# A change to a kernel

A Trainium2 kernel in Tile for eight cores. Each change is traced through the code before it is run; then its result is given, and at the end why.

## The inputs

From the reference program:

~~~python
kernel_name = 'mk_cond_seq_d1_seqx_r4_8a4a62'
~~~

The reference program's inputs, by name, type and shape, before any split over the cores:

~~~text
x: bfloat16 [16, 256, 256]
cond_1024: bfloat16 [16, 256]
L0_cond_adaln_mamba_w: bfloat16 [256, 768]
L0_cond_adaln_mamba_b: bfloat16 [768]
L0_cond_adaln_mlp_w: bfloat16 [256, 768]
L0_cond_adaln_mlp_b: bfloat16 [768]
L0_cond_mlp_w1: bfloat16 [256, 512]
L0_cond_mlp_w2: bfloat16 [256, 512]
L0_cond_mlp_w3: bfloat16 [512, 256]
L0_cond_fwd_in_w: bfloat16 [256, 1024]
L0_cond_fwd_xproj_w: bfloat16 [512, 640]
L0_cond_fwd_dt_bias: bfloat16 [512]
L0_cond_fwd_A_log: bfloat16 [512, 64]
L0_cond_fwd_D: bfloat16 [512]
L0_cond_fwd_out_w: bfloat16 [512, 256]
L0_cond_bwd_in_w: bfloat16 [256, 1024]
L0_cond_bwd_xproj_w: bfloat16 [512, 640]
L0_cond_bwd_dt_bias: bfloat16 [512]
L0_cond_bwd_A_log: bfloat16 [512, 64]
L0_cond_bwd_D: bfloat16 [512]
L0_cond_bwd_out_w: bfloat16 [512, 256]
~~~

## The kernel

This version passes the check below.

~~~python
from concourse import mybir
BF = mybir.dt.bfloat16
F32 = mybir.dt.float32
ALU = mybir.AluOpType
ACTF = mybir.ActivationFunctionType
ENG = mybir.EngineType
EPS = 1e-5
PRE = "L0_cond_"
DIRS = ("fwd", "bwd")
T = 512
L = 256
TC = 8
def input_shard_spec():
    ax = ("core_a", "core_b", "hbm")
    return {"x": (ax, None, None), "cond_1024": (ax, None)}
def kernel(tc, ins, outs):
    nc = tc.nc
    W = {k[len(PRE):]: v[:] for k, v in ins.items() if k.startswith(PRE)}
    x, cond, out = ins["x"][:], ins["cond_1024"][:], outs[0][:]
    with tc.sbuf_pool(name="const", bufs=1) as cp:
        IJ = cp.tile([128, 3, 128], BF, name="IJ")
        M16 = cp.tile([128, 16], BF, name="M16")
        maskq = cp.tile([128, 2], F32, name="maskq")
        M64 = cp.tile([128, 64], BF, name="M64")
        ones = cp.tile([1, 128], BF, name="ones")
        nc.gpsimd.memset(IJ[:], 0.0)
        def diag(ap, n, base, step):
            nc.gpsimd.affine_select(out=ap, in_=ap, pattern=[[step, n]], compare_op=ALU.not_equal, fill=1.0, base=base, channel_multiplier=1)
        diag(IJ[:, 0, :], 128, 0, -1)
        diag(IJ[:, 1, 0:64], 64, -63, 1)
        diag(IJ[:, 1, 64:128], 64, -127, 1)
        diag(IJ[:, 2, 64:128], 64, 0, -1)
        diag(IJ[:, 2, 0:64], 64, -64, -1)
        m16f = cp.tile([128, 16], F32, name="m16f")
        nc.vector.tensor_reduce(out=m16f[:], in_=IJ[:, 0, :].rearrange("p (l j) -> p j l", j=16), axis=mybir.AxisListType.X, op=ALU.add)
        nc.vector.tensor_copy(out=M16[:], in_=m16f[:])
        nc.vector.tensor_tensor(out=M64[:], in0=IJ[:, 0, 0:64], in1=IJ[:, 0, 64:128], op=ALU.add)
        nc.gpsimd.memset(maskq[:], 0.0)
        for l in range(4):
            nc.gpsimd.memset(maskq[32 * l:32 * l + 32, l % 2:l % 2 + 1], 1.0)
        nc.gpsimd.memset(ones[:], 1.0)
        mhalf = cp.tile([128, 4], F32, name="mhalf")
        nc.gpsimd.memset(mhalf[:], -0.5)
        xt = cp.tile([128, 4, 256], BF, name="xt")
        ow, dD = {}, {}
        xs, sz, dtX, Ut, Ax, dcb, yg, ysb, CT, bc = {}, {}, {}, {}, {}, {}, {}, {}, {}, {}
        for d in DIRS:
            xs[d] = cp.tile([128, 4, T], BF, name=f"xs_{d}")
            sz[d] = cp.tile([128, 4, T], BF, name=f"sz_{d}")
            dtX[d] = cp.tile([128, 8, L], BF, name=f"dtX_{d}")
            Ut[d] = cp.tile([128, 4, 512], BF, name=f"Ut_{d}")
            Ax[d] = cp.tile([128, 2, 2, 8, 64], BF, name=f"Ax_{d}")
            dcb[d] = cp.tile([128, 4, 128], BF, name=f"dcb_{d}")
            CT[d] = cp.tile([128, L], BF, name=f"CT_{d}")
            bc[d] = cp.tile([128, 4, 128], BF, name=f"bc_{d}")
            ysb[d] = cp.tile([128, 4, 512], BF, name=f"ysb_{d}")
            dD[d] = cp.tile([128, 4, 128], BF, name=f"dD_{d}")
            ow[d] = cp.tile([128, 4, 256], BF, name=f"ow_{d}")
        g1 = cp.tile([128, 256], F32, name="g1")
        g2 = cp.tile([128, 256], F32, name="g2")
        m2 = cp.tile([128, 4, 2], F32, name="m2")
        def layernorm(pool, src, name):
            st = pool.tile([128, 4, 6], F32, name=f"st_{name}")
            mv = pool.tile([128, 4, 2], F32, name=f"mv_{name}")
            rs = pool.tile([128, 4], F32, name=f"rs_{name}")
            xn = pool.tile([128, 4, 256], BF, name=f"xn_{name}")
            for k in range(4):
                nc.vector.bn_stats(out=st[:, k, :], in_=src[:, k, :])
                nc.vector.bn_aggr(out=mv[:, k, :], in_=st[:, k, :])
            nc.vector.tensor_scalar(out=rs[:], in0=mv[:, :, 1], scalar1=EPS, scalar2=None, op0=ALU.add)
            nc.gpsimd.tensor_tensor(out=rs[:], in0=rs[:], in1=mhalf[:], op=ALU.pow)
            for k in range(4):
                nc.vector.tensor_scalar(out=xn[:, k, :], in0=src[:, k, :], scalar1=mv[:, k, 0:1], scalar2=rs[:, k:k + 1], op0=ALU.subtract, op1=ALU.mult)
            return xn
        CH = [1, 2] + [4] * 11 + [TC] * 26
        CT0 = [1 + sum(CH[:c]) for c in range(len(CH))]
        CHUNK = [0] + [c for c, n in enumerate(CH) for _ in range(n)]
        GN = [min(8, 16 // n) for n in CH]
        NB = [32 // g for g in GN]
        END = [sum(NB[:c + 1]) for c in range(len(CH))]
        ORDER = [(c, f, g0, r) for c, n in enumerate(CH) for f in range(2) for g0 in range(0, 8, GN[c]) for r in range(2)]
        Bx, E, A, Y, H, TMP, Cx = {}, {}, {}, {}, {}, {}, {}
        with (
            tc.sbuf_pool(name="early", bufs=1) as ep,
            tc.psum_pool(name="psA", bufs=2) as psA,
            tc.manual_schedule(engines={ENG.PE, ENG.DVE, ENG.Activation, ENG.Pool}),
        ):
            emitted = 0
            def make_B(d, tb, h, lo, hi, eng):
                if lo == 0:
                    Bx[d, tb, h] = ep.tile([128, 32, 64], BF, name=f"Bx_{d}", bufs=2)
                n = hi - lo
                eng.tensor_tensor(out=Bx[d, tb, h][:, lo:hi], in0=bc[d][:, tb, 0:64].unsqueeze(1).to_broadcast([128, n, 64]), in1=M64[:, 32 * h + lo:32 * h + hi].unsqueeze(2).to_broadcast([128, n, 64]), op=ALU.mult)
            def put_C(d, tb, h):
                view = Cx[d, h][:].rearrange("p (t s) -> p t s", s=65)[:, :, 32 * h]
                t0 = tb * 64 + h * 32
                nc.gpsimd.tensor_copy(out=view, in_=CT[d][:, t0:t0 + 32])
            def make_E(d, c, eng):
                e = E[d, c] = ep.tile([128, 8, TC, 16], BF, name=f"E_{d}", bufs=2)
                n, t0 = CH[c], CT0[c]
                eng.tensor_tensor(out=e[:, :, 0:n], in0=dtX[d][:, :, t0:t0 + n].unsqueeze(3).to_broadcast([128, 8, n, 16]), in1=M16[:].unsqueeze(1).unsqueeze(1).to_broadcast([128, 8, n, 16]), op=ALU.mult)
            def bank():
                nonlocal emitted
                if emitted >= len(ORDER):
                    return
                c, f, g0, r = ORDER[emitted]
                emitted += 1
                d, n = DIRS[f], CH[c]
                G = GN[c]
                if g0 == 0 and r == 0:
                    A[d, c] = ep.tile([128, TC, 512], BF, name=f"A_{d}", bufs=3)
                ag = psA.tile([128, 512], F32, name="arg")
                R = slice(r * 64, r * 64 + 64)
                for g in range(G):
                    for q in range(2):
                        for b in range(2):
                            o = ag[b * 64:b * 64 + 64, g * 32 * n:(g + 1) * 32 * n].rearrange("p (t q e) -> p q t e", q=2, e=16)[:, q]
                            nc.tensor.matmul(o, lhsT=Ax[d][R, b, q, g0 + g, :], rhs=E[d, c][R, g0 + g, 0:n, :], start=True, stop=True)
                o = A[d, c][:, 0:n].rearrange("p t (g r e) -> p g t r e", g=8, r=2)[:, g0:g0 + G, :, r, :]
                nc.scalar.activation(out=o, in_=ag[:, 0:G * n * 32].rearrange("p (g t e) -> p g t e", g=G, t=n), func=ACTF.Exp, scale=-1.0)
                if g0 + G == 8 and r == 1 and c + 2 < len(CH):
                    make_E(d, c + 2, nc.gpsimd)
            cb = {}
            adw, inx, inz, xpw, alog, dtb, Dk, adT, adr, hT, dtbf = {}, {}, {}, {}, {}, {}, {}, {}, {}, {}, {}
            for s in ("mamba", "mlp"):
                adw[s] = ep.tile([128, 2, 768], BF, name=f"adw_{s}")
                adT[s] = ep.tile([128, 4], BF, name=f"adT_{s}")
                adr[s] = ep.tile([1, 256], BF, name=f"adr_{s}")
            for d in DIRS:
                inz[d] = ep.tile([128, 2, 512], BF, name=f"inz_{d}")
                xpw[d] = ep.tile([128, 4, 640], BF, name=f"xpw_{d}")
                hT[d] = ep.tile([128, 2, 4, 2, 64], BF, name=f"hT_{d}")
                cb[d] = ep.tile([128, 4], F32, name=f"cb_{d}")
                Dk[d] = ep.tile([128, 4], BF, name=f"Dk_{d}")
            cT = ep.tile([128, 2, 2], BF, name="cT")
            cB = ep.tile([128, 2, 2, 64], BF, name="cB")
            S = ep.tile([128, 2, 2, 128], BF, name="S")
            u, dt = sz, ysb
            def modvec(ps, s, m):
                for c in range(4):
                    o = ps[:, 2 * c:2 * c + 2]
                    for k in range(2):
                        nc.tensor.matmul(o, lhsT=adw[s][:, k, c * 128:(c + 1) * 128], rhs=cT[:, k, :], start=(k == 0), stop=(k == 1))
                pv = ps[:, 0:8].rearrange("p (c b) -> p c b", c=4)
                nc.vector.tensor_tensor(out=m[:], in0=pv, in1=adT[s][:].unsqueeze(2).to_broadcast([128, 4, 2]), op=ALU.add)
                nc.vector.tensor_scalar(out=m[:, 2:4, :], in0=m[:, 2:4, :], scalar1=1.0, scalar2=None, op0=ALU.add)
            def gate(s, g):
                ps = psA.tile([128, 512], F32, name="arg")
                for k in range(2):
                    nc.tensor.matmul(ps[:, :256], lhsT=cB[:, k].rearrange("p b i -> p (b i)"), rhs=adw[s][:, k, 512:768], start=(k == 0), stop=False)
                nc.tensor.matmul(ps[:, :256], lhsT=ones[:], rhs=adr[s][:], start=False, stop=True)
                nc.scalar.activation(out=g[:], in_=ps[:, :256], func=ACTF.Copy)
            def zproj(d, m):
                ps = psA.tile([128, 512], F32, name="arg")
                for k in range(2):
                    nc.tensor.matmul(ps[:], lhsT=inz[d][:, k, m * 128:(m + 1) * 128], rhs=hT[d][:, k].rearrange("p a b t -> p (a b t)"), start=(k == 0), stop=(k == 1))
                nc.scalar.activation(out=sz[d][:, m, :], in_=ps[:], func=ACTF.Silu)
            def permute_rest(d, dg):
                ps = psA.tile([128, 512], F32, name="arg")
                tok = dt[d][:, dg, :].rearrange("p (k b i) -> p k b i", k=4, b=2)
                for jj in range(2):
                    for b in range(2):
                        nc.tensor.matmul(ps[:, jj * 192:(jj + 1) * 192], lhsT=S[:, jj, b, :], rhs=tok[:, 1:4, 1 - b, :], start=(b == 0), stop=(b == 1))
                nc.scalar.activation(out=dtX[d][:, 2 * dg:2 * dg + 2, 64:256], in_=ps[:, 0:384].rearrange("p (g t) -> p g t", g=2), func=ACTF.Copy)
            def c_state(ps, d, lo, hi):
                n = (hi - lo) * 64
                for b in range(2):
                    for k in range(4):
                        nc.tensor.matmul(ps[b * 64:(b + 1) * 64, 0:n], lhsT=xpw[d][:, k, 576:640], rhs=xs[d][:, k, :].rearrange("p (k b i) -> p k b i", k=4, b=2)[:, lo:hi, 1 - b, :], start=(k == 0), stop=(k == 3))
                return CT[d][:, lo * 64:hi * 64], ps[:, 0:n]
            def c_rest(d):
                o, i_ = c_state(psA.tile([128, 512], F32, name="arg"), d, 1, 4)
                nc.scalar.activation(out=o, in_=i_, func=ACTF.Copy)
            def u_tok(ps, d, tb):
                for m in range(4):
                    nc.tensor.matmul(ps[:, m * 128:(m + 1) * 128], lhsT=u[d][:, m, tb * 128:(tb + 1) * 128], rhs=IJ[:, 0, :], start=True, stop=True)
            def u_rest(d, tb):
                ps = psA.tile([128, 512], F32, name="arg")
                u_tok(ps, d, tb)
                nc.scalar.activation(out=Ut[d][:, tb, :], in_=ps[:], func=ACTF.Copy)
            with (
                tc.sbuf_pool(name="pre", bufs=1) as pp,
                tc.psum_pool(name="psP", bufs=6) as ps0,
            ):
                def misc():
                    return ps0.tile([128, 512], F32, name="misc")
                def load(eng, dst, src):
                    eng.dma_start(out=dst, in_=src)
                def kp(w):
                    return w.rearrange("(k p) n -> p k n", p=128)
                c2 = pp.tile([2, 256], BF, name="c2")
                for d in DIRS:
                    inx[d] = pp.tile([128, 2, 512], BF, name=f"inx_{d}")
                    alog[d] = pp.tile([128, 4, 64], BF, name=f"alog_{d}")
                    dtb[d] = pp.tile([128, 4], BF, name=f"dtb_{d}")
                load(nc.scalar, c2[:], cond)
                load(nc.sync, xt[0:64], x[1].rearrange("(k p) d -> p k d", p=64))
                load(nc.scalar, xt[64:128], x[0].rearrange("(k p) d -> p k d", p=64))
                load(nc.sync, adw["mamba"][:], kp(W["adaln_mamba_w"]))
                load(nc.scalar, adT["mamba"][:], W["adaln_mamba_b"][0:512].rearrange("(k p) -> p k", p=128))
                for d in DIRS:
                    load(nc.sync, alog[d][:], kp(W[f"{d}_A_log"]))
                for d in DIRS:
                    load(nc.sync, inx[d][:], kp(W[f"{d}_in_w"][:, 0:512]))
                for d in DIRS:
                    load(nc.scalar, dtb[d][:], W[f"{d}_dt_bias"].rearrange("(k p) -> p k", p=128))
                for d in DIRS:
                    load(nc.sync, xpw[d][:], kp(W[f"{d}_xproj_w"]))
                for d in DIRS:
                    load(nc.sync, inz[d][:], kp(W[f"{d}_in_w"][:, 512:1024]))
                load(nc.sync, adw["mlp"][:], kp(W["adaln_mlp_w"]))
                for s in ("mamba", "mlp"):
                    load(nc.sync, adr[s][:], W[f"adaln_{s}_b"][512:768].unsqueeze(0))
                load(nc.sync, adT["mlp"][:], W["adaln_mlp_b"][0:512].rearrange("(k p) -> p k", p=128))
                for d in DIRS:
                    load(nc.sync, Dk[d][:], W[f"{d}_D"].rearrange("(k p) -> p k", p=128))
                for d in DIRS:
                    load(nc.sync, ow[d][:], kp(W[f"{d}_out_w"]))
                wz = ysb["fwd"][:, 0, :]
                nc.vector.memset(wz, 0.0)
                def warm(n, cols=512):
                    ps = misc()
                    for _ in range(n):
                        nc.tensor.matmul(ps[:, 0:cols], lhsT=wz[:, 0:128], rhs=wz[:, 0:cols], start=True, stop=True)
                warm(8)
                st = pp.tile([128, 4, 6], F32, name="st")
                mv = pp.tile([128, 4, 2], F32, name="mv")
                rs = pp.tile([128, 4], F32, name="rs")
                xn = pp.tile([128, 4, 256], BF, name="xn")
                nc.gpsimd.memset(S[:], 0.0)
                for jj in range(2):
                    for b in range(2):
                        nc.gpsimd.tensor_copy(out=S[:, jj, b, :].rearrange("p (q c e) -> p q c e", q=4, c=2)[:, :, b, :], in_=IJ[:, 0, jj * 64:jj * 64 + 64].rearrange("p (q e) -> p q e", q=4))
                ps = misc()
                for k in range(2):
                    nc.tensor.matmul(ps[:, 2 * k:2 * k + 2], lhsT=c2[:, k * 128:(k + 1) * 128], rhs=IJ[0:2, 2, 64:66], start=True, stop=True)
                for bp in range(2):
                    nc.vector.tensor_copy(out=cT[:, :, bp], in_=ps[:, 0:4].rearrange("p (k b) -> p k b", k=2)[:, :, 1 - bp])
                for k in range(4):
                    nc.vector.bn_stats(out=st[:, k, :], in_=xt[:, k, :])
                    nc.vector.bn_aggr(out=mv[:, k, :], in_=st[:, k, :])
                nc.vector.tensor_scalar(out=rs[:], in0=mv[:, :, 1], scalar1=EPS, scalar2=None, op0=ALU.add)
                nc.gpsimd.tensor_tensor(out=rs[:], in0=rs[:], in1=mhalf[:], op=ALU.pow)
                m1 = pp.tile([128, 4, 2], F32, name="m1")
                modvec(misc(), "mamba", m1)
                for k in range(4):
                    nc.vector.tensor_scalar(out=xn[:, k, :], in0=xt[:, k, :], scalar1=mv[:, k, 0:1], scalar2=rs[:, k:k + 1], op0=ALU.subtract, op1=ALU.mult)
                Ae = {d: pp.tile([128, 4, 64], BF, name=f"Ae_{d}") for d in DIRS}
                for d in DIRS:
                    nc.scalar.activation(out=Ae[d][:], in_=alog[d][:], func=ACTF.Exp)
                nc.scalar.preload_act_table(ACTF.Silu)
                def spread_A(d):
                    for b in range(2):
                        ps = misc()
                        for jj in range(2):
                            nc.tensor.matmul(ps[:, jj * 256:(jj + 1) * 256], lhsT=S[:, jj, b, :], rhs=Ae[d][:].rearrange("p g s -> p (g s)"), start=True, stop=True)
                        for q in range(2):
                            o = Ax[d][:, b, q].rearrange("p (g j) s -> p j g s", j=2)
                            i_ = ps[:].rearrange("p (j g s) -> p j g s", j=2, g=4)
                            if q == 0:
                                nc.scalar.activation(out=o, in_=i_, func=ACTF.Copy, scale=maskq[:, 0:1])
                            else:
                                nc.vector.tensor_scalar(out=o, in0=i_, scalar1=maskq[:, 1:2], scalar2=None, op0=ALU.mult)
                for d in DIRS:
                    spread_A(d)
                warm(4)
                for f, d in enumerate(DIRS):
                    for dm in range(2):
                        ps = misc()
                        for tb in range(4):
                            o = (tb, 3 - tb)[f]
                            nc.tensor.matmul(ps[:, o * 128:(o + 1) * 128], lhsT=xn[:, tb, dm * 128:(dm + 1) * 128], rhs=IJ[:, f, :], start=True, stop=True)
                        for bp in range(2):
                            o = hT[d][:, dm, :, bp, :]
                            i_ = ps[:].rearrange("p (k b i) -> p k b i", k=4, b=2)[:, :, bp, :]
                            if bp == 0:
                                nc.vector.tensor_scalar(out=o, in0=i_, scalar1=m1[:, 2 + dm, bp:bp + 1], scalar2=m1[:, dm, bp:bp + 1], op0=ALU.mult, op1=ALU.add)
                            else:
                                nc.scalar.activation(out=o, in_=i_, func=ACTF.Identity, scale=m1[:, 2 + dm, bp:bp + 1], bias=m1[:, dm, bp:bp + 1])
                warm(3)
                for d in DIRS:
                    for m in range(4):
                        ps = misc()
                        for k in range(2):
                            nc.tensor.matmul(ps[:], lhsT=inx[d][:, k, m * 128:(m + 1) * 128], rhs=hT[d][:, k].rearrange("p a b t -> p (a b t)"), start=(k == 0), stop=(k == 1))
                        nc.scalar.activation(out=xs[d][:, m, :], in_=ps[:], func=ACTF.Silu)
                for d in DIRS:
                    dtbf[d] = pp.tile([128, 4], F32, name=f"dtbf_{d}")
                    nc.vector.tensor_copy(out=dtbf[d][:], in_=dtb[d][:])
                for d in DIRS:
                    for h in range(2):
                        Cx[d, h] = ep.tile([128, 32 * 65], BF, name=f"Cx_{d}{h}")
                        nc.gpsimd.memset(Cx[d, h][:], 0.0)
                def xproj(d, o, m, lo, hi):
                    for k in range(4):
                        nc.tensor.matmul(o, lhsT=xpw[d][:, k, m * 128:(m + 1) * 128], rhs=xs[d][:, k, lo:hi], start=(k == 0), stop=(k == 3))
                def soft(d, m, lo, hi, i_):
                    nc.scalar.activation(out=dt[d][:, m, lo:hi], in_=i_, func=ACTF.Softplus, bias=dtbf[d][:, m:m + 1])
                def bc_tok(d, lo, hi):
                    ps = misc()
                    for tb in range(lo, hi):
                        for k in range(4):
                            nc.tensor.matmul(ps[:, tb * 128:(tb + 1) * 128], lhsT=xs[d][:, k, tb * 128:(tb + 1) * 128], rhs=xpw[d][:, k, 512:640], start=(k == 0), stop=(k == 3))
                    nc.vector.tensor_copy(out=bc[d][:, lo:hi].rearrange("p a b -> p (a b)"), in_=ps[:, lo * 128:hi * 128])
                def permute0(d):
                    ps = misc()
                    for g in range(8):
                        tok = dt[d][:, g // 2, 0:128].rearrange("p (b i) -> p b i", b=2)
                        for b in range(2):
                            nc.tensor.matmul(ps[:, g * 64:(g + 1) * 64], lhsT=S[:, g % 2, b, :], rhs=tok[:, 1 - b, :], start=(b == 0), stop=(b == 1))
                    nc.vector.tensor_copy(out=dtX[d][:, :, 0:64], in_=ps[:].rearrange("p (g t) -> p g t", g=8))
                for d in DIRS:
                    ps = misc()
                    for m in range(4):
                        xproj(d, ps[:, m * 128:(m + 1) * 128], m, 0, 128)
                    for m in range(4):
                        soft(d, m, 0, 128, ps[:, m * 128:(m + 1) * 128])
                    nc.vector.tensor_tensor(out=u[d][:, :, 0:128], in0=dt[d][:, :, 0:128], in1=xs[d][:, :, 0:128], op=ALU.mult)
                for d in DIRS:
                    for m in range(4):
                        ps = misc()
                        xproj(d, ps[:, 0:384], m, 128, 512)
                        soft(d, m, 128, 512, ps[:, 0:384])
                    permute0(d)
                    make_E(d, 0, nc.vector)
                    bc_tok(d, 0, 1)
                    make_B(d, 0, 0, 0, 8, nc.vector)
                    ps = misc()
                    u_tok(ps, d, 0)
                    nc.vector.tensor_copy(out=Ut[d][:, 0, :], in_=ps[:])
                for d in DIRS:
                    make_E(d, 1, nc.vector)
                for d in DIRS:
                    o, i_ = c_state(misc(), d, 0, 1)
                    nc.vector.tensor_copy(out=o, in_=i_)
                for d in DIRS:
                    bc_tok(d, 1, 4)
                    prod = pp.tile([128, 4, 64], F32, name=f"prod_{d}")
                    nc.vector.tensor_tensor(out=prod[:], in0=bc[d][:, :, 0:64], in1=bc[d][:, :, 64:128], op=ALU.mult)
                    nc.vector.tensor_reduce(out=cb[d][:], in_=prod[:], axis=mybir.AxisListType.X, op=ALU.add)
                for _ in range(END[0]):
                    bank()
                for d in DIRS:
                    put_C(d, 0, 0)
                for _ in range(NB[1]):
                    bank()
                for d in DIRS:
                    make_B(d, 0, 0, 8, 32, nc.gpsimd)
                for d in DIRS:
                    nc.vector.tensor_tensor(out=u[d][:, :, 128:512], in0=dt[d][:, :, 128:512], in1=xs[d][:, :, 128:512], op=ALU.mult)
            with (
                tc.sbuf_pool(name="scan", bufs=1, reuse_waits="tile") as sp,
                tc.psum_pool(name="psS", bufs=2, reuse_waits="tile") as ps1,
            ):
                def outer(d, t):
                    H[d, t] = ps1.tile([128, 512], F32, name=f"H_{d}")
                    tb, tt = divmod(t, 64)
                    h, i = divmod(tt, 32)
                    for b in range(2):
                        q = slice((1 - b) * 64, (1 - b) * 64 + 64)
                        nc.tensor.matmul(H[d, t][b * 64:b * 64 + 64, :], lhsT=Bx[d, tb, h][q, i, :], rhs=Ut[d][q, tb, :], start=True, stop=(t == 0))
                def cterm(t, b):
                    tb, tt = divmod(t, 64)
                    h, i = divmod(tt, 32)
                    q = slice(b * 64, b * 64 + 64)
                    for f, d in enumerate(DIRS):
                        p = b ^ f
                        if (d, tb) not in Y:
                            Y[d, tb] = ps1.tile([128, 512], F32, name=f"Y_{d}", bufs=1)
                        nc.tensor.matmul(Y[d, tb][p * 64:p * 64 + 64, :], lhsT=Cx[d, h][q, i * 64:(i + 1) * 64], rhs=TMP[d, t][q, :], start=(t == 1 or tt == 0), stop=(tt == 63))
                    if b == 1:
                        return
                    if tt == 63:
                        for d in DIRS:
                            nc.scalar.activation(out=ysb[d][:, tb, :], in_=Y[d, tb][:], func=ACTF.Copy)
                    if tt % 32 == 31 and tb + 1 < 4:
                        for d in DIRS:
                            make_B(d, tb + 1, h, 0, 32, nc.gpsimd)
                            put_C(d, tb + 1, h)
                LEAD = 4
                for t in (1, 0):
                    for d in DIRS:
                        outer(d, t)
                pend = [(t, b) for t in range(1, L) for b in (1, 0)]
                hold = 0
                pe = act = 0.0
                boost = False
                def can_c(t):
                    return hold == 0 and pend and pend[0][0] < t
                def next_c():
                    nonlocal hold, pe, act
                    ct, b = pend.pop(0)
                    cterm(ct, b)
                    pe += 0.132
                    if ct % 64 == 63 and b == 0:
                        hold = 3
                        act += 0.956
                def can_a(t):
                    return emitted < len(ORDER) and ORDER[emitted][0] <= CHUNK[t - 1] + 2
                def next_a():
                    nonlocal pe, act
                    bank()
                    pe += 0.132
                    act += 0.478
                def unit(t, f, goal):
                    nonlocal hold, pe, act, boost
                    n = 2 * t + f
                    pe = max(0.0, pe - 0.602) + 0.263
                    act = max(0.0, act - 0.602)
                    hold = max(0, hold - 1)
                    def lag():
                        return n - 2 * pend[0][0] - 3 + pend[0][1] if can_c(t) else -1
                    def put(nC, nA):
                        for _ in range(nC):
                            if can_c(t):
                                next_c()
                        for _ in range(nA):
                            if can_a(t):
                                next_a()
                    while lag() >= 10:
                        next_c()
                    if emitted == len(ORDER):
                        put(1 + (lag() >= 2 and pe < 0.35), 0)
                        if ends and pe < 0.5:
                            fn, args = ends.pop(0)
                            fn(*args)
                            pe += 0.53
                        return
                    if jobs and jobs[0][0] <= t and act < 0.3 and pe < 0.4 and hold == 0 and lag() < 5:
                        _, cost, fn, args = jobs.pop(0)
                        fn(*args)
                        pe += cost
                        act += 0.45
                        return
                    late = goal + LEAD - emitted
                    if not can_c(t):
                        put(0, 0 if act > 0.6 else 1 + (late > 0 and act < 0.2))
                        return
                    match = ORDER[emitted][3] != pend[0][1]
                    calm = act < 0.2 and pe < 0.35
                    if boost:
                        boost = False
                        put(1, 2)
                    elif lag() >= 1 and late > 0 and calm and match:
                        put(2, 2)
                    elif lag() >= 2 and late <= 0 and pe < 0.35:
                        put(2, 0)
                    elif late > 0 and match and calm:
                        boost = True
                        put(1, 2)
                    elif match:
                        put(1, 1)
                    else:
                        put(1, 2 if late > 0 and act < 0.3 else 0)
                def late_pool():
                    for d in DIRS:
                        put_C(d, 0, 1)
                        make_B(d, 0, 1, 0, 32, nc.gpsimd)
                def late_misc():
                    nc.gpsimd.tensor_copy(out=cB[:], in_=cT[:].unsqueeze(3).to_broadcast([128, 2, 2, 64]))
                    for d in DIRS:
                        nc.gpsimd.tensor_tensor(out=dcb[d][:], in0=IJ[:, 0:1, :].to_broadcast([128, 4, 128]), in1=cb[d][:].unsqueeze(2).to_broadcast([128, 4, 128]), op=ALU.mult)
                        nc.gpsimd.tensor_tensor(out=dD[d][:], in0=IJ[:, 0:1, :].to_broadcast([128, 4, 128]), in1=Dk[d][:].unsqueeze(2).to_broadcast([128, 4, 128]), op=ALU.mult)
                def modvec2():
                    modvec(psA.tile([128, 512], F32, name="arg"), "mlp", m2)
                jobs = [(6 + 3 * (4 * f + m), 0.4, permute_rest, (d, m)) for f, d in enumerate(DIRS) for m in range(4)]
                jobs += [(30, 0.4, c_rest, (d,)) for d in DIRS]
                jobs += [(40 + 6 * tb, 0.27, u_rest, (d, tb)) for tb in range(1, 4) for d in DIRS]
                ends = [(modvec2, ()), (gate, ("mamba", g1)), (gate, ("mlp", g2))] + [(zproj, (d, m)) for d in DIRS for m in range(4)]
                for t in range(1, L):
                    if t == 14:
                        late_pool()
                    if t == 100:
                        late_misc()
                    while emitted < END[CHUNK[t]]:
                        bank()
                    for f, d in enumerate(DIRS):
                        tmp = TMP[d, t] = sp.tile([128, 512], BF, name=f"tmp_{d}", bufs=8)
                        c = CHUNK[t]
                        i = t - CT0[c]
                        nc.vector.tensor_tensor(out=tmp[:], in0=H[d, t - 1][:], in1=A[d, c][:, i, :], op=ALU.mult)
                        if t + 1 < L:
                            if t + 2 < L:
                                outer(d, t + 1)
                            for b in range(2):
                                q = slice(b * 64, b * 64 + 64)
                                nc.tensor.matmul(H[d, t][q, :], lhsT=IJ[q, 0, b * 64:b * 64 + 64], rhs=tmp[q, :], start=False, stop=True)
                        goal = END[c] + (NB[c + 1] * (2 * i + f + 1) // (2 * CH[c]) if c + 1 < len(CH) else 0)
                        unit(t, f, goal)
                while pend:
                    next_c()
                for fn, args in ends:
                    fn(*args)
        with (
            tc.sbuf_pool(name="tail", bufs=1, reuse_waits="tile") as tp,
            tc.psum_pool(name="psT", bufs=6, reuse_waits="tile") as ps2,
        ):
            def tmisc():
                return ps2.tile([128, 512], F32, name="tmisc")
            w1 = tp.tile([128, 2, 512], BF, name="w1")
            w2 = tp.tile([128, 2, 512], BF, name="w2")
            w3 = tp.tile([128, 4, 256], BF, name="w3")
            nc.sync.dma_start(out=w1[:], in_=W["mlp_w1"].rearrange("(k p) n -> p k n", p=128))
            nc.sync.dma_start(out=w2[:], in_=W["mlp_w2"].rearrange("(k p) n -> p k n", p=128))
            nc.sync.dma_start(out=w3[:], in_=W["mlp_w3"].rearrange("(k p) n -> p k n", p=128))
            for f, d in enumerate(DIRS):
                yg[d] = tp.tile([128, 4, T], BF, name=f"yg_{d}")
                for tb in range(4):
                    ps = tmisc()
                    for dg in range(4):
                        o = ps[:, dg * 128:(dg + 1) * 128]
                        nc.tensor.matmul(o, lhsT=ysb[d][:, tb, dg * 128:(dg + 1) * 128], rhs=IJ[:, (2, 0)[f], :], start=True, stop=False)
                        nc.tensor.matmul(o, lhsT=Ut[d][:, tb, dg * 128:(dg + 1) * 128], rhs=dcb[d][:, tb, :], start=False, stop=False)
                        nc.tensor.matmul(o, lhsT=dD[d][:, dg, :], rhs=xs[d][:, dg, tb * 128:(tb + 1) * 128], start=False, stop=True)
                    s = slice(tb * 128, (tb + 1) * 128)
                    nc.vector.tensor_tensor(out=yg[d][:, :, s], in0=ps[:].rearrange("p (g t) -> p g t", g=4), in1=sz[d][:, :, s], op=ALU.mult)
            ob = tp.tile([128, 4, 256], BF, name="ob")
            for k in range(4):
                ps = tmisc()
                for dg in range(4):
                    nc.tensor.matmul(ps[:, :256], lhsT=yg["bwd"][:, dg, k * 128:(k + 1) * 128], rhs=ow["bwd"][:, dg, :], start=(dg == 0), stop=(dg == 3))
                nc.vector.tensor_copy(out=ob[:, k, :], in_=ps[:, :256])
            x1 = tp.tile([128, 4, 256], F32, name="x1")
            for k in range(4):
                ps = tmisc()
                nc.tensor.matmul(ps[:, :256], lhsT=IJ[:, 1, :], rhs=ob[:, 3 - k, :], start=True, stop=False)
                for dg in range(4):
                    nc.tensor.matmul(ps[:, :256], lhsT=yg["fwd"][:, dg, k * 128:(k + 1) * 128], rhs=ow["fwd"][:, dg, :], start=False, stop=(dg == 3))
                nc.vector.tensor_tensor(out=x1[:, k, :], in0=ps[:, :256], in1=g1[:], op=ALU.mult)
                nc.vector.tensor_tensor(out=x1[:, k, :], in0=x1[:, k, :], in1=xt[:, k, :], op=ALU.add)
            xn2 = layernorm(tp, x1, "ln2")
            h2T = tp.tile([128, 2, 4, 128], BF, name="h2T")
            for dm in range(2):
                ps = tmisc()
                for tb in range(4):
                    nc.tensor.matmul(ps[:, tb * 128:(tb + 1) * 128], lhsT=xn2[:, tb, dm * 128:(dm + 1) * 128], rhs=IJ[:, 0, :], start=True, stop=True)
                for bp in range(2):
                    s = slice(bp * 64, bp * 64 + 64)
                    nc.vector.tensor_scalar(out=h2T[:, dm, :, s], in0=ps[:].rearrange("p (k t) -> p k t", k=4)[:, :, s], scalar1=m2[:, 2 + dm, bp:bp + 1], scalar2=m2[:, dm, bp:bp + 1], op0=ALU.mult, op1=ALU.add)
            gT = tp.tile([128, 4, T], BF, name="gT")
            for m in range(4):
                p1 = tmisc()
                for k in range(2):
                    nc.tensor.matmul(p1[:], lhsT=w1[:, k, m * 128:(m + 1) * 128], rhs=h2T[:, k].rearrange("p a b -> p (a b)"), start=(k == 0), stop=(k == 1))
                sg1 = tp.tile([128, T], BF, name="sg1", bufs=2)
                nc.scalar.activation(out=sg1[:], in_=p1[:], func=ACTF.Silu)
                p2 = tmisc()
                for k in range(2):
                    nc.tensor.matmul(p2[:], lhsT=w2[:, k, m * 128:(m + 1) * 128], rhs=h2T[:, k].rearrange("p a b -> p (a b)"), start=(k == 0), stop=(k == 1))
                nc.vector.tensor_tensor(out=gT[:, m, :], in0=p2[:], in1=sg1[:], op=ALU.mult)
            fin = tp.tile([128, 4, 256], BF, name="fin")
            for k in range(4):
                ps = tmisc()
                for m in range(4):
                    nc.tensor.matmul(ps[:, :256], lhsT=gT[:, m, k * 128:(k + 1) * 128], rhs=w3[:, m, :], start=(m == 0), stop=(m == 3))
                ft = tp.tile([128, 256], F32, name="ft", bufs=2)
                nc.vector.tensor_tensor(out=ft[:], in0=ps[:, :256], in1=g2[:], op=ALU.mult)
                nc.vector.tensor_tensor(out=fin[:, k, :], in0=ft[:], in1=x1[:, k, :], op=ALU.add)
            every = tp.tile([128, 8, 1024], BF, name="every")
            with tc.collective(replica_groups=[list(range(8))], shared_outs=[every[:]], sems=1) as cc:
                (recv,) = cc.sems
                cc.remote_dma_broadcast_einops(every[:], fin[:].rearrange("p k d -> p (k d)"), remote_sem=recv, repeat="R p f -> S p R f")
                cc.wait_inc(recv, 16, acquire=[every[:]])
            for r in range(8):
                for bp in range(2):
                    eng = (nc.sync, nc.scalar)[(r + bp) % 2]
                    eng.dma_start(out=out[2 * r + 1 - bp].rearrange("(k p) d -> p k d", p=64), in_=every[bp * 64:bp * 64 + 64, r, :].rearrange("p (k d) -> p k d", k=4))
~~~

## The check

Each version is built for the chip and then run in the instruction-level simulator with its race detector on. The run must end, and the outputs must be finite and agree with the reference within bounds. A version can fail by a data race, a semaphore race, a deadlock, NaN or inf, wrong values, a read of memory that it has not written, or a refusal by the build. The simulator fills memory that was never written with NaN and refuses most reads of bytes that still belong to an earlier tile. Tile gives a tile its slot at its first write; tiles of one tag take their slots in the order in which the code first writes them, while other ready work may be reordered; a deadlock over slots is found when the kernel is built.

## Change 1, to the kernel above

~~~diff
--- before.py
+++ after.py
@@ -72,7 +72,7 @@
             for k in range(4):
                 nc.vector.tensor_scalar(out=xn[:, k, :], in0=src[:, k, :], scalar1=mv[:, k, 0:1], scalar2=rs[:, k:k + 1], op0=ALU.subtract, op1=ALU.mult)
             return xn
-        CH = [1, 2] + [4] * 11 + [TC] * 26
+        CH = [1, 2, 4] + [TC] * 31
         CT0 = [1 + sum(CH[:c]) for c in range(len(CH))]
         CHUNK = [0] + [c for c, n in enumerate(CH) for _ in range(n)]
         GN = [min(8, 16 // n) for n in CH]
@@ -426,7 +426,7 @@
                             fn(*args)
                             pe += 0.53
                         return
-                    if jobs and jobs[0][0] <= t and act < 0.3 and pe < 0.4 and hold == 0 and lag() < 5:
+                    if jobs and jobs[0][0] <= t and (jobs[0][0] <= t - 6 or act < 0.3 and pe < 0.4 and hold == 0 and lag() < 5):
                         _, cost, fn, args = jobs.pop(0)
                         fn(*args)
                         pe += cost
@@ -463,8 +463,8 @@
                         nc.gpsimd.tensor_tensor(out=dD[d][:], in0=IJ[:, 0:1, :].to_broadcast([128, 4, 128]), in1=Dk[d][:].unsqueeze(2).to_broadcast([128, 4, 128]), op=ALU.mult)
                 def modvec2():
                     modvec(psA.tile([128, 512], F32, name="arg"), "mlp", m2)
-                jobs = [(6 + 3 * (4 * f + m), 0.4, permute_rest, (d, m)) for f, d in enumerate(DIRS) for m in range(4)]
-                jobs += [(30, 0.4, c_rest, (d,)) for d in DIRS]
+                jobs = [(10 + 2 * f, 0.4, c_rest, (d,)) for f, d in enumerate(DIRS)]
+                jobs += [(14 + 3 * (4 * f + m), 0.4, permute_rest, (d, m)) for f, d in enumerate(DIRS) for m in range(4)]
                 jobs += [(40 + 6 * tb, 0.27, u_rest, (d, tb)) for tb in range(1, 4) for d in DIRS]
                 ends = [(modvec2, ()), (gate, ("mamba", g1)), (gate, ("mlp", g2))] + [(zproj, (d, m)) for d in DIRS for m in range(4)]
                 for t in range(1, L):
~~~

### Trace

1. The diff, hunk by hunk.
   - `CH = [1, 2, 4] + [TC] * 31`: alters chunk lengths, hence `CT0`, `GN`, `NB`, `END`, `ORDER`, the columns of `dtX` each `make_E` reads, and the rotation of tags `E_{d}` (2), `A_{d}` (3) and `arg` (2 PSUM banks).
   - The job condition: a job six steps overdue runs regardless of `act`, `pe`, `hold` and `lag()`.
   - `jobs`: `c_rest` moves to 10 and 12 (writes `CT` 64:256), `permute_rest` to 14..35 (writes `dtX` 64:256).

2. Lengths. 1+2+4+31·8 = 255, the same as 1+2+44+208, so t = 1..255 is covered. `CT0` is 1, 2, 4, 8, 16, ..., with chunk 9 at 56, chunk 10 at 64 and chunk 33 at 248. `GN` is 8, 8, 4, 2, ...; `ag` widths `G*n*32` are 256, 512, 512, 512, so each fits one 2 KiB bank. `NB` is 4, 4, 8, 16, ...; `END` is 4, 8, 16, 32, ..., with END[c] = 16(c-1) from c = 2, ending at 512. Shapes stay legal and no tile grows.

3. Does any `make_E` read `dtX` columns that are not yet written? `permute0` fills 0:64. Chunks 0..9 end at column 63. Chunk 10 is the first to need `permute_rest`; its `make_E` is emitted when chunk 8 finishes for that direction, at emitted = 104 (fwd) and 112 (bwd).

4. When are those counts reached? At t = 40..47 the chunk is 7, and goal = 96 + 2i + f + 1. Banks go out at about one per unit; `put(1, 1)` keeps `late` constant, while extra banks need `late > 0` or the single following boost, so the overshoot beyond goal + 4 is about two. At t = 41, f = 0, goal is 99, so emitted is at most about 105. Count 112 comes near t = 44 or 45. `can_a` is looser, since it opens chunk 8 at t = 33, but it does not by itself emit.

5. When are the permutes done? The fwd jobs are due at 14, 17, 20, 23 and forced by 29. The bwd jobs are due at 26, 29, 32, 35, and the last is forced at t = 41. The new clause skips `act`, `pe`, `hold` and `lag()`, and only one job falls overdue every three steps, with two units per step. Thus writes precede the reads at 104 and 112. The bwd margin is about three steps, and the force bounds it.

6. Is the source of the late permutes still intact? `dt` is `ysb`, overwritten by the `Y` copy when `tt == 63`, so at t = 63 or later. The last permute is by 41. `u_rest` reads `sz`, which only `zproj` in `ends` overwrites, after all 512 banks. `Ut` block 1 is forced by t = 52, before `outer(d, 64)` at t = 63. These close.

7. `c_rest` earlier: it reads `xs` and `xpw`, complete before the scan, through an `arg` tile drained by ScalarE. `put_C(d, 1, 0)` reads columns 64:96 after `cterm(31, 0)`, while `c_rest` is forced by 18. `late_pool` reads only 32:64.

8. Slot cycles. `A[d, c]` needs the readers of chunk c-3 to be written earlier. `can_a` gives c ≤ CHUNK[t-1] + 2, so c-3 lies at or before CHUNK[t-1] - 1, all emitted. The forced `while` only emits CHUNK[t]. `E[d, c+2]` reuses the slot of `E[d, c]`, whose last matmul was just issued. Every `arg` tile is filled by PE and read by the next ScalarE instruction, so rotation by two holds.

9. Can forced jobs delay `cterm` so that `tmp` (bufs 8) closes a cycle? Each job skips `put`, but `while lag() >= 10: next_c()` runs first, leaving at most 9. Around t = 63 `hold = 3` blocks two units, giving at most 11 at n = 2t-1, so pend is at least t-7 and `cterm(t-8)` is written before `tmp[t]`. It fits exactly. `Y` reuse is still waited on by dependency.

10. Startup: before the scan, 4 + 4 banks are emitted, making E for chunks 2 and 3 (columns 4..15). At t = 8 chunk 3 is completed by the `while` if needed, after its E exists. Arithmetic per time step is unchanged.

11. The riskiest access is `make_E(bwd, 10)` reading column 64 onward; the line `jobs[0][0] <= t - 6` places its writer by t = 41. No fault found; the forecast is a pass, with residual doubt over the paced margins.

Verdict before the run: it passes the check (chance of passing: 88 in 100).

### Result

The version passed the check.

## Why change 1 passed

A near version read memory that it had not written, or went out of bounds:

~~~text
concourse.bass_interp.WorkerFailure: Worker process crashed during simulation: 1 (exit code 1), 2 (exit code 1), 3 (exit code 1), 4 (exit code 1), 5 (exit code 1), 6 (exit code 1), 7 (exit code 1), 8 (exit code 1)
Worker 1 raised RuntimeError: Attempt to read data for sbuf tensor CT_fwd_137 (id: 20) accessed memory that's uninitialized
(The other workers' errors are in this exception's `raised`, and on stderr.)
~~~

From that version to this one:

~~~diff
--- before.py
+++ after.py
@@ -427,5 +427,5 @@
                             pe += 0.53
                         return
-                    if jobs and jobs[0][0] <= t and act < 0.3 and pe < 0.4 and hold == 0 and lag() < 5:
+                    if jobs and jobs[0][0] <= t and (jobs[0][0] <= t - 6 or act < 0.3 and pe < 0.4 and hold == 0 and lag() < 5):
                         _, cost, fn, args = jobs.pop(0)
                         fn(*args)
@@ -464,6 +464,6 @@
                 def modvec2():
                     modvec(psA.tile([128, 512], F32, name="arg"), "mlp", m2)
-                jobs = [(6 + 3 * (4 * f + m), 0.4, permute_rest, (d, m)) for f, d in enumerate(DIRS) for m in range(4)]
-                jobs += [(30, 0.4, c_rest, (d,)) for d in DIRS]
+                jobs = [(10 + 2 * f, 0.4, c_rest, (d,)) for f, d in enumerate(DIRS)]
+                jobs += [(14 + 3 * (4 * f + m), 0.4, permute_rest, (d, m)) for f, d in enumerate(DIRS) for m in range(4)]
                 jobs += [(40 + 6 * tb, 0.27, u_rest, (d, tb)) for tb in range(1, 4) for d in DIRS]
                 ends = [(modvec2, ()), (gate, ("mamba", g1)), (gate, ("mlp", g2))] + [(zproj, (d, m)) for d in DIRS for m in range(4)]
~~~

The easiest break is `CT` columns 64 onward. `c_rest` is their only writer. `put_C(d, 1, 0)`, called inside `cterm(31, 0)`, reads columns 64:96. `can_c` requires `pend[0][0] < t`, so that read is written at t = 32 or later.

Here `c_rest` heads `jobs` with due steps 10 and 12, and `jobs[0][0] <= t - 6` forces the two out by t = 16 and t = 18 whatever `act`, `pe`, `hold` and `lag()` say.

The near version queued `c_rest` at 30 behind eight `permute_rest` jobs and let a job out only when every load condition held. A starved queue therefore put `put_C` in program order before its writer, and Tile cannot order a read after a write not yet issued. The message names `CT_fwd` as uninitialized. It does not name the reader, which is likely `put_C("fwd", 1, 0)`: `late_pool` reads only 32:64, already written. The first kernel ran the same queue safely, likely because its eleven chunks of 4 kept `goal` rising by one bank per unit from t = 4 to t = 43, where the new `CH` makes it rise by two per unit at t = 4 to 7; no line guaranteed it.

The same clause forces the last bwd permute by t = 41, before bank 112 makes `E` for chunk 10, which starts at column 64.

The rule comes from the code and the message.

On a chip. No chip run of this version is shown, and a pass in the simulator leaves that open.

The trace in hindsight. The forecast was right. One sentence of step 8 is false: not every `arg` tile is read by ScalarE, since `modvec2` passes its `arg` tile to `modvec`, where `nc.vector.tensor_tensor` reads it. That reader is still written right after the matmuls, so the rotation by two holds. Step 7 decided it for `CT`: forced by 18, read after `cterm(31, 0)`. Steps 3 to 5 closed the matching risk for `dtX`.

Recounted and confirmed: `END` totals 512, chunk 10 starts at 64, its `make_E` falls at 104 and 112, and a lag of at most 11 at n = 2t - 1 leaves `cterm(t - 8)` written before `tmp[t]`.

Step 7 did not show that the old order and gate could fail; the near version's message shows it. The pass settles the doubt over the bwd margin and the `tmp` slots in the checker.

To carry over. When work is issued by a load-paced job queue and chunk sizes change, find for each job the first step at which its output is read, and check that queue order plus an unconditional deadline writes it earlier.
